# Four-layer scan and feed-forward model over gathered four-token context embeddings

A Trainium2 kernel in raw Bass, and a series of changes to it. Each change is traced through the code, then its result is given.

The kernel runs 16 sequences of 512 tokens through four layers and an output projection, in rounds of eight steps that carry two sequences each. Pool sums the rows of `ORDER` = 4 context positions by accumulating gathers, token rows into `G` and rows of the projected table `ptab` into `pacc`; for the first eight tiles this is done by `first_tokens` and `first_projected`. Vector, Scalar, Tensor and Pool share the norms, scans, feed-forward products and projection, while SP loads weights and stores results. Storage is reused: `w2` lies over `w1f`, and `weff`, `wof`, `bfs` and `bh` lie in `we`. Every hand-over between queues and DMAs is ordered by explicit semaphore counts.

## The inputs

The reference program's inputs, by name, type and shape:

~~~text
x: int32 [16, 512]
L0_tok_W: float32 [1024, 4100]
L0_tok_b: float32 [1024]
L0_attn_Win: float32 [128, 1024]
L0_attn_bin: float32 [128]
L0_attn_ln1_w: float32 [4, 128]
L0_attn_ln1_b: float32 [4, 128]
L0_attn_phz_re: float32 [4, 128]
L0_attn_phz_im: float32 [4, 128]
L0_attn_lc_re: float32 [4, 128]
L0_attn_lc_im: float32 [4, 128]
L0_attn_sc_lin: float32 [4, 128]
L0_attn_ln2_w: float32 [4, 128]
L0_attn_ln2_b: float32 [4, 128]
L0_attn_W1: float32 [4, 512, 128]
L0_attn_b1: float32 [4, 512]
L0_attn_W2: float32 [4, 128, 512]
L0_attn_b2: float32 [4, 128]
L0_attn_lnl_w: float32 [128]
L0_attn_lnl_b: float32 [128]
L0_attn_Wout: float32 [1024, 128]
L0_attn_bout: float32 [1024]
L0_ffn_W: float32 [1024, 1024]
L0_ffn_bias: float32 [1024]
L0_ffn_A: float32 [16, 16, 1024]
L0_ffn_Bf: float32 [16, 1024, 16]
L0_ffn_coeffs: float32 [16]
L0_ffn_scales: float32 [16]
~~~

## The kernel

This version passes the check below. Parts that the changes do not touch are left out, as marked.

~~~python
import concourse.bass as bass
from concourse import mybir
from contextlib import ExitStack
P = 128
ABSMAX = bass.bass_isa.ReduceOp.absmax
VOCAB, DIM, DFF, DEPTH = 1024, 128, 512, 4
NSEQ, SEQ = 16, 512
ORDER = 4
EXP = 16 * 16
TILES = NSEQ * SEQ // P
TPS = SEQ // P
STEPS = 2 * TPS
ROUNDS = NSEQ // 2
ROWS = ORDER * (VOCAB + 1)
EPS = 1e-5
ZUP = 256.0
WUP = 4096.0
PCOLS = {}
_at = 0
for _n, _w in (("ln1_w", 4), ("ln1_b", 4), ("phz_re", 4), ("phz_im", 4), ("lc_re", 4), ("lc_im", 4),
               ("sc_lin", 4), ("ln2_w", 4), ("ln2_b", 4), ("b2", 4), ("b1", 16), ("lnl_w", 1),
               ("lnl_b", 1), ("tok_b", 8), ("coeffs", 2), ("scales", 2)):
    PCOLS[_n] = (_at, _w)
    _at += _w
PWIDTH = _at
def program(nc, idx, tok_wt, tok_w, cols, tok_b, win, bin_, w1t, w2t, woutt, bout, ffn_wt, ffn_bias,
# ... lines 27 to 29 left out
    ALU, ACT, AX = mybir.AluOpType, mybir.ActivationFunctionType, mybir.AxisListType
    HV = VOCAB // 2
    VC = VOCAB // P
    FC = DFF // P
    KC = EXP // P
    ctx = ExitStack()
    with ctx:
        def sb(name, shape, dt=f32):
            return ctx.enter_context(nc.sbuf_tensor(name, shape, dt))
        def pb(name, shape, dt=f32):
            return ctx.enter_context(nc.psum_tensor(name, shape, dt))
        def sem(name):
            return ctx.enter_context(nc.semaphore(name))
        ident = sb("ident", [P, P])
        sc_parts = sb("sc_parts", [P, P], bf16)
        par = sb("par", [P, PWIDTH])
        idx_sb = sb("idx_sb", [P, TILES, ORDER], i32)
        idx_now = sb("idx_now", [P, ORDER], i32)
        idx_first = sb("idx_first", [P, STEPS, ORDER], i32)
        eps_t = sb("eps_t", [P, TPS])
        mhalf = sb("mhalf", [P, TPS])
        w1h = sb("w1h", [P, DEPTH * DFF], f16)
        w1l = sb("w1l", [P, DEPTH * DFF], f16)
        w2 = sb("w2", [P, DEPTH, FC, DIM])
        woh = sb("woh", [P, VOCAB], f16)
        wol = sb("wol", [P, VOCAB], f16)
        we = sb("we", [P, VC, 2, VOCAB], f16)
        bias_parts = sb("bias_parts", [P, VOCAB], bf16)
        cosT = sb("cosT", [P, DEPTH, SEQ])
# ... lines 59 to 63 left out
        G = sb("G", [P, STEPS, VOCAB])
# ... lines 65 to 78 left out
        AR = sb("AR", [P, 3 * VOCAB])
# ... lines 80 to 90 left out
        TC = pb("TC", [P, SEQ])
        TF = pb("TF", [P, SEQ])
        F1 = [pb("F1a", [P, SEQ]), pb("F1b", [P, SEQ])]
        FO = pb("FO", [P, VOCAB])
        FW = pb("FW", [P, VOCAB])
# ... lines 96 to 99 left out
        win_sb = conv[:, 4:6, :].rearrange("p a b -> p (a b)")
        winT = ezT[0][:, :, :].rearrange("p a b -> p (a b)").bitcast(f32).rearrange("p (v d) -> p v d", v=VC)
        w1f = w2[:, :, :, :].rearrange("p a b c -> p (a b c)")
        la = AR[:, 0:2 * VOCAB].rearrange("p (k i) -> p k i", k=KC)
        lb = [AR[:, 2 * VOCAB:3 * VOCAB], ezT[1][:, :, :].rearrange("p a b -> p (a b)").bitcast(f32)]
        wsum = [ezT[0][:, :, :].rearrange("p a b -> p (a b)").bitcast(f32), H1[:, STEPS - 1, :]]
        tmp = [conv[:, 2 * n:2 * n + 2, :].rearrange("p a b -> p (a b)").rearrange("p (l m) -> p l m", l=DEPTH) for n in range(2)]
        lnlb = lzf[:, :]
        weff = we[:, :, :, :].rearrange("p v h o -> p (v h o)").bitcast(f32).rearrange("p (v o) -> p v o", v=VC)
        wof, bfs, bh = weff[:, 0, :], weff[:, 1, :], weff[:, 2, 0:HV].bitcast(bf16)
        def S(n, w=DEPTH):
            return sm[:, n:n + w]
# ... lines 112 to 121 left out
        def pcol(name, n=0, w=1):
            return par[:, PCOLS[name][0] + n:PCOLS[name][0] + n + w]
        s_par, s_idx, s_rows, s_win, s_w1, s_wo, s_w2, s_weff, s_lora, s_bo = (
            sem(n) for n in ("par_in", "idx_in", "rows_in", "win_in", "w1_in", "wo_in", "w2_in",
                             "ffnw_in", "lora_in", "bout_in"))
# ... lines 127 to 142 left out
        s_lbs, s_lad, s_max, s_red = sem("lora_b_weighted"), sem("lora_added"), sem("wmax_part"), sem("wmax_all")
        s_hi, s_lo, s_whi, s_wlo = sem("w_hi"), sem("w_lo"), sem("dense_hi"), sem("dense_lo")
        s_fill = sem("g_filled")
        s_scaled = sem("w_scale")
        s_gT, s_gP = sem("g_token_sum"), sem("g_projected_sum")
        s_fT, s_fP = ([sem("first_%s_sum%d" % (n, q)) for q in range(2)] for n in ("token", "projected"))
        s_ix, s_mv = sem("idx_now_ready"), sem("h1_moved")
        i_st, i_mv, i_ve, i_rs, i_h = (sem("in_" + n) for n in ("stats", "meanvar", "vareps", "rstd", "h"))
# ... lines 151 to 160 left out
        def after(eng, s, v):
            if not (isinstance(v, int) and v <= 0):
                eng.wait_ge(s, v)
        def held(eng, v):
            return v if isinstance(v, int) else eng.to_reg(v)
        class Round:
            def __init__(self, p):
                n = p if isinstance(p, int) else 3
                self.p = p
                self.layers = n < ROUNDS
                self.first, self.n = n == 0, n
            def lora(self, k):
                return 2 * (k - 3) if self.first and 3 <= k < 3 + VC // 2 else None
            def ffn(self, k):
                return 0 <= STEPS * self.n + k - 1 < STEPS * ROUNDS
            def end(self, k):
                return self.n >= 1 and k < STEPS
            def end_mm(self, k):
                return 0 <= STEPS * (self.n - 1) + k - 1 < TILES
            def end_late(self, k):
                return 0 <= STEPS * (self.n - 1) + k - 2 < TILES
            def gather(self, k):
                return STEPS <= STEPS * self.n + 7 + k < TILES
            def stats(self, k):
                return STEPS <= STEPS * self.n + 6 + k < TILES
            def stats_at(self, k):
                return [n for n in ((0, 1), (), *((m,) for m in range(2, STEPS)))[k] if self.stats(n)] if k < STEPS else []
            def last(self, k):
                return k < 2 and self.n >= 1
            def steps(self):
                return STEPS + 2 if self.n == ROUNDS else STEPS
        def rounds(eng, body):
            body(Round(0))
            body(Round(1))
            with eng.Fori(2, ROUNDS - 1) as p:
                body(Round(p))
            body(Round(ROUNDS - 1))
            body(Round(ROUNDS))
        block = ctx.enter_context(nc.Block())
        @block.sync
        def _(sp):
            tokv = tok_w.rearrange("(v p) j -> p v j", p=P)
            def block_in(b):
                n = 512 if b < 8 else ROWS - 8 * 512
                for half in range(2):
                    if b >= 2:
                        sp.wait_ge(s_ptp, 2 * (b - 2) + half + 1)
                    sp.dma_start(wblk[b % 2][half][:, :, 0:n], tokv[:, 4 * half:4 * half + 4, 512 * b:512 * b + n]).then_inc(s_wblk[b % 2][half], 16)
            sp.dma_start(par[:, :], cols).then_inc(s_par, 16)
            sp.dma_start(win_sb, win).then_inc(s_win, 16)
            block_in(0)
            sp.dma_start(tokb_row[:, :], tok_b.partition_broadcast(P)).then_inc(s_tb, 16)
            sp.dma_start(idx_sb[:, :, :], idx).then_inc(s_idx, 16)
            sp.dma_start(bin_row[:, :], bin_.partition_broadcast(P)).then_inc(s_rows, 16)
            sp.dma_start(bfs, ffn_bias.partition_broadcast(P)).then_inc(s_bf, 16)
            sp.dma_start(w1f, w1t).then_inc(s_w1, 16)
            block_in(1)
            sp.dma_start(wof, woutt).then_inc(s_wo, 16)
            sp.dma_start(bo_row[:, :], bout.partition_broadcast(P)).then_inc(s_bo, 16)
            for b in range(2, 9):
                block_in(b)
            sp.wait_ge(s_fP[0], 16 * TPS * ORDER)
            sp.dma_start(la, lora_a).then_inc(s_lora, 16)
            for q in range(KC):
                sp.dma_start(lb[q], lora_bt[:, q, :]).then_inc(s_lora, 16)
            sp.wait_ge(s_lo, 1)
            sp.dma_start(w2[:, :, :, :], w2t).then_inc(s_w2, 16)
            sp.wait_ge(s_lo, 2)
            sp.wait_ge(s_fT[1], 16 * TPS * (ORDER - 1))
            sp.dma_start(weff[:, :, :], ffn_wt).then_inc(s_weff, 16)
            def body(r):
                for k in range(r.steps()):
                    if r.end_late(k):
                        tau = STEPS * (r.p - 1) + k - 2
                        sp.wait_ge(e_out, 2 * tau + 2)
                        sp.dma_start(out[bass.ds(tau * P, P), HV:VOCAB], oh[:, :]).then_inc(s_out_b, 16)
                    if r.end_mm(k):
                        tau = STEPS * (r.p - 1) + k - 1
                        sp.wait_ge(e_out, 2 * tau + 1)
                        sp.dma_start(out[bass.ds(tau * P, P), 0:HV], h2[(k - 1) % 2][:, 0:HV]).then_inc(s_out[(k - 1) % 2], 16)
            rounds(sp, body)
            sp.wait_ge(s_out[0], 16 * TILES // 2)
            sp.wait_ge(s_out[1], 16 * TILES // 2)
            sp.wait_ge(s_out_b, 16 * TILES)
            for b in range(2):
                sp.wait_ge(s_ptd[b], 64)
            sp.wait_ge(s_ptl, 16)
        @block.gpsimd
        def _(pool):
            nc.gpsimd.memset(ident[:, :], 0.0).then_inc(s_pl, 1)
            nc.gpsimd.memset(eps_t[:, :], EPS)
            nc.gpsimd.memset(mhalf[:, :], -0.5).then_inc(s_const, 1)
            pool.wait_ge(s_pl, 1)
            nc.gpsimd.affine_select(out=ident[:, :], in_=ident[:, :], compare_op=ALU.not_equal, fill=1.0, base=0,
                                    pattern=[[-1, P]], channel_multiplier=1).then_inc(s_const, 1)
            def gather_tok(slot, ix, k, done=s_gT):
                nc.gpsimd.indirect_dma_start(G[:, slot, :], None, tok_wt, bass.IndirectOffsetOnAxis(ap=ix[:, k:k + 1].bitcast(u32), axis=0),
                                             compute_op=ALU.add).then_inc(done, 16)
            def gather_proj(slot, ix, first, rows=ROWS, done=s_gP):
                nc.gpsimd.indirect_dma_start(pacc[:, slot, :], None, ptab[0:rows, :], bass.IndirectOffsetOnAxis(ap=ix.bitcast(u32), axis=0),
                                             compute_op=ALU.bypass if first else ALU.add).then_inc(done, 16)
            nc.gpsimd.memset(t4, 0.5).then_inc(s_pl, 1)
            pool.wait_ge(s_pl, 2)
            pool.wait_ge(s_dv, 1)
            nc.gpsimd.tensor_tensor(mag, mag2, t4, ALU.pow).then_inc(s_pmag, 1)
            pool.wait_ge(s_idx2, 4)
            nc.gpsimd.tensor_copy(idx_first[:, :, :], idx_sb[:, 0:STEPS, :]).then_inc(s_pl, 1)
            pool.wait_ge(s_pl, 3)
            def first_tokens(s, k):
                if k == 0:
                    pool.wait_ge(s_fill, TPS * (s + 1))
                after(pool, s_fT[s], 16 * TPS * k)
                for t in range(TPS * s, TPS * s + TPS):
                    gather_tok(t, idx_first[:, t, :], k, s_fT[s])
            def first_projected(s, k):
                last = ((k + 1) * (VOCAB + 1) - 1) // 512
                pool.wait_ge(s_ptd[0], 16 * min(last // 2 + 1, 4))
                pool.wait_ge(s_ptd[1], 16 * min((last + 1) // 2, 4))
                if last == 8:
                    pool.wait_ge(s_ptl, 16)
                after(pool, s_fP[s], 16 * TPS * k)
                for t in range(TPS * s, TPS * s + TPS):
                    gather_proj(t, idx_first[:, t, k:k + 1], k == 0, (k + 1) * (VOCAB + 1), s_fP[s])
            def rstd(n, tiles, mvsem, vesem, rssem, v, at=0):
                q = slice(at, at + tiles)
                pool.wait_ge(mvsem, v + 1)
                nc.gpsimd.tensor_tensor(ve[n][:, q], mv[n][:, q, 1], eps_t[:, 0:tiles], ALU.add).then_inc(vesem, 1)
                pool.wait_ge(vesem, v + 1)
                nc.gpsimd.tensor_tensor(rs[n][:, q], ve[n][:, q], mhalf[:, 0:tiles], ALU.pow).then_inc(rssem, 1)
            def first_projected_both(k):
                for s in range(2):
                    first_projected(s, k)
            first_tokens(0, 0)
            first_tokens(0, 1)
            first_tokens(0, 2)
            first_projected_both(0)
            first_tokens(0, 3)
            first_projected_both(1)
            for n in range(2):
                pool.wait_ge(s_max, n + 1)
                nc.gpsimd.partition_all_reduce(wmax[:, n + 1:n + 2], wmaxp[:, n + 1:n + 2], P, ABSMAX).then_inc(s_red, 1)
            first_projected(0, 2)
            for t in range(TPS):
                rstd("i", 1, i_mv, i_ve, i_rs, t, t)
            first_projected(0, 3)
            first_tokens(1, 0)
            first_projected(1, 2)
            def body(r):
                p = r.p
                for k in range(STEPS):
                    def gather_round(kk):
                        if not r.gather(k):
                            return
                        tau, slot = STEPS * p + 7 + k, (7 + k) % STEPS
                        before = held(pool, 64 * (tau - STEPS) + 16 * kk)
                        if kk > 0:
                            pool.wait_ge(s_const, 2)
                        after(pool, s_gT, before)
                        after(pool, s_gP, before)
                        if kk == 0:
                            nc.gpsimd.tensor_copy(idx_now[:, :], idx_sb[:, bass.ds(tau, 1), :].rearrange("p a b -> p (a b)")).then_inc(s_ix, 1)
                            filled, used = held(pool, tau + 1), held(pool, 2 * (p if k else p - 1) + slot // TPS + 1)
                            copied = held(pool, tau - STEPS + 1)
                            pool.wait_ge(s_const, 2)
                            pool.wait_ge(s_ix, copied)
                            pool.wait_ge(s_fill, filled)
                            pool.wait_ge(i_h, used)
                        gather_tok(slot, idx_now[:, :], kk)
                        gather_proj(slot, idx_now[:, kk:kk + 1], kk == 0)
                    if k == 0:
                        gather_round(0)
                    if r.first and k == 1:
                        for t in range(TPS, STEPS):
                            rstd("i", 1, i_mv, i_ve, i_rs, t, t)
                    if r.layers:
                        rstd("c", TPS, c_mv, c_ve, c_rs, STEPS * p + k)
                    if r.ffn(k):
                        rstd("f", TPS, f_mv, f_ve, f_rs, STEPS * p + k - 1)
                    if r.last(k):
                        rstd("l", TPS, l_mv, l_ve, l_rs, 2 * (p - 1) + k)
                    if k > 0:
                        gather_round(0)
                    if r.first and k == 0:
                        first_tokens(1, 1)
                        first_projected(1, 3)
                    if r.layers:
                        u, L = STEPS * p + k, k // 2
                        pool.wait_ge(c_x, u + 1)
                        after(pool, c_y, u)
                        nc.gpsimd.tensor_tensor(cxc, cx, cosT[:, L, :], ALU.mult).then_inc(c_rot, 1)
                        nc.gpsimd.tensor_tensor(cxs, cx, sinT[:, L, :], ALU.mult).then_inc(c_rot, 1)
                    gather_round(1)
                    if k == 0:
                        gather_round(2)
                    if r.end(k):
                        rstd("e", 1, e_mv, e_ve, e_rs, STEPS * (p - 1) + k)
                    if k > 0:
                        gather_round(2)
                    gather_round(3)
                    if r.first and k == 0:
                        first_tokens(1, 2)
                        first_tokens(1, 3)
                    if r.first and k == 2:
                        pool.wait_ge(s_max, 3)
                        nc.gpsimd.partition_all_reduce(dmax, dmaxp, P, ABSMAX).then_inc(s_red, 1)
                    for n in r.stats_at(k):
                        rstd("i", 1, i_mv, i_ve, i_rs, STEPS * p + 6 + n, (6 + n) % STEPS)
            rounds(pool, body)
        @block.scalar
        def _(act):
            act.wait_ge(s_winp, 1)
            nc.scalar.activation(winT.rearrange("p v d -> p (v d)"), FO[:, :], ACT.Copy).then_inc(s_winT, 1)
            act.wait_ge(s_pmag, 1)
            nc.scalar.activation(rad, mag, ACT.Tanh).then_inc(s_rad, 1)
            def fill(slot):
                nc.scalar.activation(G[:, slot, :], tokb_row[:, :], ACT.Copy).then_inc(s_fill, 1)
            act.wait_ge(s_tb, 16)
            for t in range(STEPS):
                fill(t)
            def high(dst, src, n):
                nc.scalar.activation(dst, src, ACT.Identity, scale=wsc[:, n:n + 1]).then_inc(s_hi, 1)
            def rows_copied(b):
                act.wait_ge(s_ptt, b + 1)
                if b >= 2:
                    act.wait_ge(s_ptd[b % 2], 16 * (b // 2))
                w = ROWS - 8 * 512
                if b < 8:
                    nc.scalar.activation(pt_rows[b % 2].rearrange("p t d -> p (t d)"), (TC, TF)[b % 2][:, :], ACT.Copy).then_inc(s_ptr, 1)
                    act.wait_ge(s_ptr, b + 1)
                    nc.scalar.dma_start(ptab[512 * b:512 * b + 512, :].rearrange("(t p) d -> p t d", p=P), pt_rows[b % 2]).then_inc(s_ptd[b % 2], 16)
                else:
                    nc.scalar.activation(pt_rows[0][0:w, 0, :], TC[0:w, 0:P], ACT.Copy).then_inc(s_ptr, 1)
                    act.wait_ge(s_ptr, 9)
                    nc.scalar.dma_start(ptab[8 * 512:ROWS, :], pt_rows[0][0:w, 0, :]).then_inc(s_ptl, 16)
            act.wait_ge(s_bp, 1)
            for b in range(9):
                n = 512 if b < 8 else ROWS - 8 * 512
                act.wait_ge(s_ptp, 2 * b + 2)
                if b >= 2:
                    act.wait_ge(s_ptt, b - 1)
                nc.scalar.activation(ptT[b % 2][:, 0:n], F1[b % 2][:, 0:n], ACT.Identity, bias=bp4).then_inc(s_pte, 1)
# ... lines 402 to 408 left out
            def dense_high(v):
                act.wait_ge(s_lad, v + 1)
                act.wait_ge(s_scaled, 3)
                nc.scalar.activation(we[:, v, 0, :], wsum[v % 2], ACT.Identity, scale=wsc[:, 0:1]).then_inc(s_whi, 1)
            def body(r):
                p = r.p
                for k in range(STEPS):
                    u, uf, tau, L, Lf = STEPS * p + k, STEPS * p + k - 1, STEPS * (p - 1) + k, k // 2, (k - 1) % STEPS // 2
                    if r.layers:
                        act.wait_ge(c_zT, u + 1)
                        after(act, c_yT, u)
                        nc.scalar.activation(cx, TC[:, :], ACT.Silu, bias=pcol("ln1_b", L), scale=pcol("ln1_w", L)).then_inc(c_x, 1)
                    if r.ffn(k):
                        act.wait_ge(f_zT, uf + 1)
                        after(act, f_f1, 4 * uf)
                        nc.scalar.activation(fzh[:, :], TF[:, :], ACT.Copy, scale=ZUP).then_inc(f_zh, 1)
                    if k > 0 and r.lora(k - 1) is not None:
                        dense_high(r.lora(k - 1) + 1)
                    if r.last(k):
                        act.wait_ge(l_zT, 2 * (p - 1) + k + 1)
                        if r.n >= 2:
                            act.wait_ge(e_wo, STEPS * (p - 2) + TPS * (k + 1))
                        nc.scalar.activation(lzh[k][:, :], TC[:, :], ACT.Copy, scale=ZUP).then_inc(l_zh, 1)
                    if r.ffn(k):
                        for c in range(FC):
                            act.wait_ge(f_f1, 4 * uf + c + 1)
                            after(act, f_f2, uf)
                            nc.scalar.activation(fg[:, c, :], F1[c % 2][:, :], ACT.Silu, bias=b1p[:, FC * Lf + c:FC * Lf + c + 1],
                                                 scale=wds[:, 1:2]).then_inc(f_g, 1)
                    def end_high():
                        act.wait_ge(e_T, tau + 1)
                        after(act, e_mm, 2 * tau - 2)
                        nc.scalar.activation(ezT[k % 2][:, 0, :], FW[:, :], ACT.Copy, scale=ZUP).then_inc(e_zh, 1)
                    if r.end(k) and k > 0:
                        end_high()
                    if r.ffn(k):
                        act.wait_ge(f_f2, uf + 1)
                        after(act, f_yT, uf)
                        if r.last(k):
                            act.wait_ge(l_zT, 2 * (p - 1) + k + 1)
                        nc.scalar.activation(fy[:, :], TF[:, :], ACT.Identity, bias=pcol("b2", Lf)).then_inc(f_y, 1)
                    if r.end(k) and k == 0:
                        end_high()
                    if r.lora(k) is not None:
                        dense_high(r.lora(k))
                    if r.n < ROUNDS - 1:
                        act.wait_ge(s_mv, u + 1)
                        fill(k)
            rounds(act, body)
        @block.tensor
        def _(pe):
            mm = nc.tensor.matmul
            def turn(dst, src, n):
                for t in range(n):
                    last = nc.tensor.transpose(dst[:, P * t:P * t + P], src[:, P * t:P * t + P], ident[:, :])
                return last
            pe.wait_ge(s_const, 2)
            pe.wait_ge(s_winc, 1)
            turn(FO, win_sb, VC).then_inc(s_winp, 1)
            pe.wait_ge(s_winT, 1)
            pe.wait_ge(s_par, 16)
            for v in range(VC):
                last = mm(TC[:, 0:1], winT[:, v, :], pcol("tok_b", v), start=v == 0, stop=v == VC - 1)
            last.then_inc(s_bpp, 1)
            pe.wait_ge(s_bp, 1)
# ... lines 474 to 485 left out
            def turn_block(b):
                pe.wait_ge(s_pte, b + 1)
                if b >= 2:
                    pe.wait_ge(s_ptr, b - 1)
                dst = (TC, TF)[b % 2]
                if b < 8:
                    turn(dst, ptT[b % 2], 4).then_inc(s_ptt, 1)
                else:
                    w = ROWS - 8 * 512
                    nc.tensor.transpose(dst[0:w, 0:P], ptT[b % 2][:, 0:w], ident[:, :]).then_inc(s_ptt, 1)
# ... lines 496 to 510 left out
            pe.wait_ge(s_ptr, 9)
            pe.wait_ge(s_lo, 2)
            def split3(dst, wh, wl, ah, al, start, stop):
                mm(dst, wh, ah, start=start, stop=False)
                mm(dst, wl, ah, start=False, stop=False)
                return mm(dst, wh, al, start=False, stop=stop)
            def lora(v):
                pe.wait_ge(s_lora, 16 * (1 + KC))
                pe.wait_ge(s_lbs, 1)
                after(pe, s_lad, v)
                for n in range(2):
                    for q in range(KC):
                        last = mm(FO[:, n * HV:n * HV + HV], la[:, q, P * v:P * v + P], lb[q][:, n * HV:n * HV + HV],
                                  start=q == 0, stop=q == KC - 1)
                last.then_inc(s_lom, 1)
            def body(r):
                p = r.p
                for k in range(STEPS + 1 if r.n == ROUNDS else STEPS):
                    u, uf, tau, Lf = STEPS * p + k, STEPS * p + k - 1, STEPS * (p - 1) + k, (k - 1) % STEPS // 2
                    def project():
                        s, t = k // TPS, k % TPS
                        pe.wait_ge(l_zl, 2 * (p - 1) + s + 1)
                        after(pe, e_zh, tau)
                        after(pe, e_zl, tau)
                        for n in range(2):
                            o = slice(n * HV, n * HV + HV)
                            mm(FW[:, o], lzh[s][:, P * t:P * t + P], woh[:, o], start=True, stop=False)
                            mm(FW[:, o], lzh[s][:, P * t:P * t + P], wol[:, o], start=False, stop=False)
                            last = mm(FW[:, o], lzl[s][:, P * t:P * t + P], woh[:, o], start=False, stop=True)
                        last.then_inc(e_wo, 1)
                    def z_conv():
                        pe.wait_ge(c_z, u + 1)
                        after(pe, c_h, u)
                        turn(TC, cz, TPS).then_inc(c_zT, 1)
                    def z_ffn():
                        pe.wait_ge(f_z, uf + 1)
                        after(pe, f_h, uf)
                        turn(TF, fz, TPS).then_inc(f_zT, 1)
                    def z_last():
                        v = 2 * (p - 1) + k
                        pe.wait_ge(l_z, v + 1)
                        if r.layers:
                            pe.wait_ge(c_x, u + 1)
                        elif k == 1:
                            pe.wait_ge(l_zl, v)
                        else:
                            pe.wait_ge(c_h, u)
                        turn(TC, fy, TPS).then_inc(l_zT, 1)
                    def end_half(n, v0=0, v1=VC):
                        tp = tau - 1
                        o = slice(n * HV, n * HV + HV)
                        if v0 == 0:
                            if n == 0:
                                if r.n == 1 and k == 1:
                                    pe.wait_ge(s_wlo, VC)
                                pe.wait_ge(e_zh, tp + 1)
                                pe.wait_ge(e_zl, tp + 1)
                            after(pe, e_out, 2 * tp - 1 + n)
                            mm(FO[:, o], sc_parts[:, :], bias_parts[:, o], start=True, stop=False)
                        for v in range(v0, v1):
# ... lines 571 to 573 left out
                            mm(FO[:, o], zh, we[:, v, 1, o], start=False, stop=False)
                            last = mm(FO[:, o], zl, we[:, v, 0, o], start=False, stop=v == VC - 1)
                        if v1 == VC:
                            last.then_inc(e_mm, 1)
                    def up(c):
                        after(pe, f_g, 4 * uf + c - 1)
                        w = slice(DFF * Lf + P * c, DFF * Lf + P * c + P)
                        split3(F1[c % 2][:, :], w1h[:, w], w1l[:, w], fzh[:, :], fzl[:, :], True, True).then_inc(f_f1, 1)
                    def z_end():
                        pe.wait_ge(e_z, tau + 1)
                        turn(FW, ez, VC).then_inc(e_T, 1)
                    def down(c):
                        pe.wait_ge(f_g, 4 * uf + c + 1)
                        return mm(TF[:, :], w2[:, Lf, c, :], fg[:, c, :], start=c == 0, stop=c == FC - 1)
                    if r.end(k) and k > 0:
                        project()
                    dense = r.end_mm(k)
                    if dense and r.last(k):
                        end_half(0, 0, VC // 2)
                    if r.layers:
                        z_conv()
                    if r.ffn(k):
                        z_ffn()
                    if dense:
                        end_half(0, VC // 2 if r.last(k) else 0)
                    if r.last(k):
                        z_last()
                    if r.lora(k) is not None:
                        lora(r.lora(k))
                    if r.first and k == 1:
                        pe.wait_ge(s_w2, 16)
                    if r.ffn(k):
                        pe.wait_ge(f_zl, uf + 1)
# ... lines 607 to 644 left out
        def _(dve):
            V = nc.vector
            done = [0]
            def chain(ins):
                done[0] += 1
                ins.then_inc(s_lo_chain, 1)
                dve.wait_ge(s_lo_chain, done[0])
# ... lines 652 to 660 left out
            dve.wait_ge(s_idx, 16)
            for k in range(ORDER):
                V.tensor_scalar(idx_sb[:, :, k], idx_sb[:, :, k], float(k * (VOCAB + 1)), None, ALU.add).then_inc(s_idx2, 1)
            dve.wait_ge(s_const, 2)
# ... lines 665 to 692 left out
            def scale(n):
                if n > 0:
                    dve.wait_ge(s_red, n)
                chain(V.tensor_scalar(wmax[:, n:n + 1], wmax[:, n:n + 1], 1e-30, None, ALU.max))
                chain(V.tensor_scalar(wds[:, n:n + 1], wmax[:, n:n + 1], 1.0 / (WUP * ZUP), None, ALU.mult))
                chain(V.reciprocal(wsc[:, n:n + 1], wmax[:, n:n + 1]))
                chain(V.tensor_scalar(wsc[:, n:n + 1], wsc[:, n:n + 1], WUP, None, ALU.mult))
                V.nop().then_inc(s_scaled, 1)
# ... lines 701 to 759 left out
            def normalise(n, dst, hs):
                for t in range(TPS):
                    last = V.tensor_scalar(dst[:, P * t:P * t + P], hs(t), mv[n][:, t, 0:1], rs[n][:, t:t + 1],
                                           ALU.subtract, ALU.mult)
                return last
            def tile_stats(slot, tau):
                if isinstance(tau, int) and tau < STEPS:
                    dve.wait_ge(s_fT[tau // TPS], 16 * TPS * ORDER)
                else:
                    dve.wait_ge(s_gT, 64 * (tau - STEPS) + 64)
# ... lines 770 to 780 left out
            dve.wait_ge(s_hi, 1)
            V.scalar_tensor_tensor(out=w1l[:, :], in0=w1f, scalar=wsc[:, 1:2], in1=w1h[:, :], op0=ALU.mult, op1=ALU.subtract).then_inc(s_lo, 1)
            dve.wait_ge(s_hi, 2)
            V.scalar_tensor_tensor(out=wol[:, :], in0=wof, scalar=wsc[:, 2:3], in1=woh[:, :], op0=ALU.mult, op1=ALU.subtract).then_inc(s_lo, 1)
            for b in range(2):
                dve.wait_ge(s_ptd[b], 64)
            dve.wait_ge(s_ptl, 16)
            def body(r):
                p = r.p
                for k in range(r.steps()):
# ... lines 791 to 797 left out
                    if layers and k < 2:
                        v = 2 * p + k
                        if r.first:
                            dve.wait_ge(s_fP[k], 16 * TPS * ORDER)
                        else:
                            dve.wait_ge(s_gP, 64 * (TPS * v + TPS - STEPS))
# ... lines 804 to 834 left out
                    def low_halves(f, l):
                        if f and ffn:
                            dve.wait_ge(f_zh, uf + 1)
                            after(dve, f_f1, 4 * uf)
                            V.scalar_tensor_tensor(out=fzl[:, :], in0=TF[:, :], scalar=ZUP, in1=fzh[:, :],
                                                   op0=ALU.mult, op1=ALU.subtract).then_inc(f_zl, 1)
                        if l and r.last(k):
                            dve.wait_ge(l_zh, 2 * (p - 1) + k + 1)
                            V.scalar_tensor_tensor(out=lzl[k][:, :], in0=TC[:, :], scalar=ZUP, in1=lzh[k][:, :],
                                                   op0=ALU.mult, op1=ALU.subtract).then_inc(l_zl, 1)
                    if r.end_late(k):
                        te = tau - 2
                        dve.wait_ge(e_mm, 2 * te + 2)
                        after(dve, s_out_b, 16 * te)
                        V.scalar_tensor_tensor(out=oh[:, :], in0=FO[:, HV:VOCAB], scalar=wds[:, 0:1], in1=h2[k % 2][:, HV:VOCAB],
                                               op0=ALU.mult, op1=ALU.add).then_inc(e_out, 1)
                    def end_sum():
                        dve.wait_ge(e_wo, tau + 1)
                        if not (r.n == 1 and k < 2):
                            dve.wait_ge(s_out[k % 2], 16 * ((STEPS // 2) * (p - 1) + k // 2))
                            dve.wait_ge(e_out, 2 * tau - 2)
                        dve.wait_ge(s_mv, tau + 1)
                        V.scalar_tensor_tensor(out=h2[k % 2], in0=FW[:, :], scalar=wds[:, 2:3], in1=H1[:, k, :],
                                               op0=ALU.mult, op1=ALU.add).then_inc(e_h2, 1)
                        dve.wait_ge(e_h2, tau + 1)
                        norm_stats("e", lambda t: h2[k % 2], 1, VOCAB, e_st, e_mv, tau)
                    def end_z():
                        dve.wait_ge(e_rs, tau + 1)
                        after(dve, e_T, tau)
                        V.tensor_scalar(ez, h2[k % 2], mv["e"][:, 0, 0:1], rs["e"][:, 0:1], ALU.subtract, ALU.mult).then_inc(e_z, 1)
                    def end_low():
                        dve.wait_ge(e_zh, tau + 1)
                        V.scalar_tensor_tensor(out=ezT[k % 2][:, 1, :], in0=FW[:, :], scalar=ZUP, in1=ezT[k % 2][:, 0, :],
                                               op0=ALU.mult, op1=ALU.subtract).then_inc(e_zl, 1)
                    def move():
                        if r.first and k == STEPS - 1:
                            dve.wait_ge(s_wlo, VC)
                        V.tensor_tensor(H1[:, k, :], G[:, k, :], bo_row[:, :], ALU.add).then_inc(s_mv, 1)
                    def scans():
                        rb = rad[:, L:L + 1].to_broadcast([P, SEQ])
                        for n, (src, dst, u0) in enumerate(((cxc, cur, u0r), (cxs, cui, u0i))):
                            dve.wait_ge(c_rot, 2 * u + n + 1)
                            V.tensor_tensor_scan(dst, rb, src, u0[:, L:L + 1], ALU.mult, ALU.add).then_inc(c_scan, 1)
                    def back():
                        for n, (src, dst, tab) in enumerate(((cur, cxc, cosT), (cui, cxs, sinT))):
                            dve.wait_ge(c_scan, 2 * u + n + 1)
                            V.scalar_tensor_tensor(out=dst, in0=src, scalar=pcol("sc_lin", L), in1=tab[:, L, :],
                                                   op0=ALU.mult, op1=ALU.mult).then_inc(c_prod, 1)
                        dve.wait_ge(c_prod, 2 * u + 2)
                        V.tensor_tensor(cy, cxc, cxs, ALU.add).then_inc(c_y, 1)
                    def lora_sum(v):
                        dve.wait_ge(s_weff, 16)
                        dve.wait_ge(s_lom, v + 1)
                        after(dve, s_wlo, v - 1)
                        V.tensor_tensor(wsum[v % 2], weff[:, v, :], FO[:, :], ALU.add).then_inc(s_lad, 1)
                    def lora_low(v):
                        dve.wait_ge(s_whi, v + 1)
                        V.scalar_tensor_tensor(out=we[:, v, 1, :], in0=wsum[v % 2], scalar=wsc[:, 0:1], in1=we[:, v, 0, :],
                                               op0=ALU.mult, op1=ALU.subtract).then_inc(s_wlo, 1)
                    def largest():
                        if k == 0:
                            dve.wait_ge(s_lora, 16 * (1 + KC))
                            for q in range(KC):
                                chain(V.tensor_scalar(lb[q], lb[q], lw[:, q:q + 1], None, ALU.mult))
                            V.nop().then_inc(s_lbs, 1)
                            chain(V.tensor_reduce(dmaxp[:, 1:2], la, AX.XY, ALU.max, apply_absolute_value=True))
                            for q in range(KC):
                                chain(V.tensor_reduce(wpart[:, q:q + 1], lb[q], AX.X, ALU.max, apply_absolute_value=True))
                            chain(V.tensor_tensor(dmaxp[:, 2:3], wpart[:, 0:1], wpart[:, 1:2], ALU.max))
                        else:
                            dve.wait_ge(s_weff, 16)
                            for q in (2 * k - 2, 2 * k - 1):
                                chain(V.tensor_reduce(wpart[:, q:q + 1], weff[:, 2 * q:2 * q + 2, :], AX.XY, ALU.max, apply_absolute_value=True))
                        if k == 2:
                            V.tensor_reduce(dmaxp[:, 0:1], wpart, AX.X, ALU.max, apply_absolute_value=True).then_inc(s_max, 1)
                    def dense_scale():
                        dve.wait_ge(s_red, 3)
                        chain(V.tensor_tensor(t1[:, 0:1], dmax[:, 1:2], dmax[:, 2:3], ALU.mult))
                        chain(V.scalar_tensor_tensor(out=wmax[:, 0:1], in0=t1[:, 0:1], scalar=float(EXP), in1=dmax[:, 0:1], op0=ALU.mult, op1=ALU.add))
                        scale(0)
                        b3 = sparts[:, 3:4].bitcast(bf16)[:, 0:1]
                        chain(V.tensor_scalar(sparts[:, 0:1], wsc[:, 0:1], ZUP, None, ALU.mult))
                        for q in range(3):
                            chain(V.tensor_copy(b3, sparts[:, 0:1]))
                            if q == 0:
                                chain(V.tensor_tensor(sparts[:, 1:2], b3, smask[:, 0:1], ALU.mult))
                            else:
                                chain(V.tensor_tensor(sparts[:, 2:3], b3, smask[:, q:q + 1], ALU.mult))
                                chain(V.tensor_tensor(sparts[:, 1:2], sparts[:, 1:2], sparts[:, 2:3], ALU.add))
                            if q < 2:
                                chain(V.tensor_tensor(sparts[:, 0:1], sparts[:, 0:1], b3, ALU.subtract))
                        chain(V.tensor_copy(sc_parts[:, :], sparts[:, 1:2].to_broadcast([P, P])))
                    def out_half():
                        tp = tau - 1
                        dve.wait_ge(e_mm, 2 * tp + 1)
                        hb = h2[(k - 1) % 2][:, 0:HV]
                        V.scalar_tensor_tensor(out=hb, in0=FO[:, 0:HV], scalar=wds[:, 0:1], in1=hb, op0=ALU.mult, op1=ALU.add).then_inc(e_out, 1)
                    def conv_sum():
                        dve.wait_ge(c_yT, u + 1)
                        V.tensor_tensor(flat(hc), flat(hc), TC[:, :], ALU.add).then_inc(c_h, 1)
                    def ffn_sum():
                        dve.wait_ge(f_yT, uf + 1)
                        V.tensor_tensor(fy[:, :] if Lf == DEPTH - 1 else flat(hf), flat(hf), TF[:, :], ALU.add).then_inc(f_h, 1)
                    if end and k == 0:
                        low_halves(True, False)
                        if layers:
                            scans()
                        low_halves(False, True)
                        if layers:
                            back()
# ... lines 945 to 993 left out
def kernel(x, L0_tok_W, L0_tok_b, L0_attn_Win, L0_attn_bin, L0_attn_ln1_w, L0_attn_ln1_b, L0_attn_phz_re,
# ... lines 995 to 1002 left out
    xs = a(x)
    ctxs = np.stack([np.pad(xs, ((0, 0), (s, 0)), constant_values=VOCAB)[:, :SEQ] for s in range(ORDER - 1, -1, -1)], -1)
    idx = c(ctxs.reshape(TILES, P, ORDER).transpose(1, 0, 2))
    per_ch = lambda v, n: a(v).reshape(n, P).T
    parts = {
# ... lines 1008 to 1017 left out
    arrays = {
        "idx": idx, "tok_wt": c(a(L0_tok_W).T), "tok_w": c(a(L0_tok_W)), "cols": cols, "tok_b": c(a(L0_tok_b)),
        "win": c(a(L0_attn_Win)), "bin": c(a(L0_attn_bin)),
        "w1t": c(W1.transpose(2, 0, 1).reshape(P, DEPTH * DFF)),
        "w2t": c(a(L0_attn_W2).transpose(0, 2, 1).reshape(DEPTH, DFF // P, P, DIM).transpose(2, 0, 1, 3)),
        "woutt": c(a(L0_attn_Wout).T), "bout": c(a(L0_attn_bout)), "ffn_wt": chunks(a(L0_ffn_W).T), "ffn_bias": c(a(L0_ffn_bias)),
        "lora_a": chunks(a(L0_ffn_A).reshape(EXP, VOCAB)),
        "lora_bt": chunks(c(a(L0_ffn_Bf).transpose(0, 2, 1)).reshape(EXP, VOCAB)),
    }
    nc = bacc.Bacc("TRN2", target_bir_lowering=False, num_devices=1)
    args = [nc.dram_tensor(n, v.shape, mybir.dt.from_np(v.dtype), kind="ExternalInput").ap() for n, v in arrays.items()]
    out = nc.dram_tensor("out", (NSEQ * SEQ, VOCAB), mybir.dt.float32, kind="ExternalOutput").ap()
    ptab = nc.dram_tensor("ptab", (ROWS, DIM), mybir.dt.float32, kind="Internal").ap()
# ... lines 1031 to 1034 left out
~~~

## The check

Each version is built for the chip and then run in the instruction-level simulator with its race detector on. The run must end, and the outputs must be finite and agree with the reference within bounds. A version can fail by a data race (a PSUM bank conflict among them), a semaphore race, a deadlock, NaN or inf, wrong values, a read of memory that it has not written, or a refusal by the build. The simulator fills memory that was never written with NaN and refuses most reads of bytes that still belong to an earlier tile.

## Change 1, to the kernel above

~~~diff
--- before.py
+++ after.py
@@ -220,6 +220,9 @@
             for b in range(2, 9):
                 block_in(b)
             sp.wait_ge(s_fP[0], 16 * TPS * ORDER)
+            sp.wait_ge(s_lo, 1)
+            sp.dma_start(w2[:, :, :, :], w2t).then_inc(s_w2, 16)
+            sp.wait_ge(s_fT[1], 16 * TPS * 2)
             sp.dma_start(la, lora_a).then_inc(s_lora, 16)
             for q in range(KC):
                 sp.dma_start(lb[q], lora_bt[:, q, :]).then_inc(s_lora, 16)
~~~

The sync queue now waits on `s_lo`, issues a load of `w2` and waits for `s_fT[1]` at `16 * TPS * 2` before loading `la` and `lb`, with the later lines unchanged. Two things are to be checked: whether every write of `w2` is ordered against the reads in `down`, and whether `first_tokens(1, 1)` can be reached without anything that waits on `s_lora`.

`w2` shares its storage with `w1f`, and Vector's first `s_lo` increment comes from the instruction that reads `w1f` for `w1l`. Either load alone is therefore safe behind `sp.wait_ge(s_lo, 1)`. The diff leaves the later `sp.dma_start(w2[:, :, :, :], w2t).then_inc(s_w2, 16)` in place, so SP issues the load twice and `s_w2` rises to 32. Between the two, SP waits for `s_fT[1]` and `s_lo`, never for `s_w2`. The Trainium skill's DMA page says that two DMAs on one queue are not ordered in their writes without a wait on the first one's full increment. The second write of `w2` races with the first.

Both copies carry equal bytes. Yet `pe.wait_ge(s_w2, 16)` before `down` can now be filled by increments of both loads while a share is missing. That fault needs the second load in flight, so the clash of writes is met first.

`first_tokens(1, 1)` sits in Pool's step 0 behind `c_mv` at 1 and `s_fT[1]` at 64. Pool's queue holds no wait on `s_lora` there and none on `s_w2`, so SP's wait for `s_fT[1]` does not keep the two loads of `w2` apart.

Verdict: it fails with a data race.

Result: the version failed with a data race.

~~~text
RaceCondition: Single-core race (core 0)
WRITE(w2) without proper synchronization with prior op WRITE(w2) that updates w2_in to 16, but this WRITE only waited on w2_in >= 0. Both are SDMA packets (numbered per (queue, engine) ring, over the whole run, in the order their producers registered them): prior is packets on HWDGE queue of SP (qSPDynamicHW) engines 0,1,2,3,4,5,6,7,8,9,10,11,12,13,14,15 (#27 on engine 0); current is packets on HWDGE queue of SP (qSPDynamicHW) engines 0,1,2,3,4,5,6,7,8,9,10,11,12,13,14,15 (#31 on engine 0): same ring (engine 0), but no packet from #27 up to (not including) #31 carries DMB or WB, and a bit on t [cut]
[cut]
~~~

## Change 2, to the kernel above

~~~diff
--- before.py
+++ after.py
@@ -220,14 +220,16 @@
             for b in range(2, 9):
                 block_in(b)
             sp.wait_ge(s_fP[0], 16 * TPS * ORDER)
+            sp.wait_ge(s_lo, 1)
+            sp.dma_start(w2[:, :, :, :], w2t).then_inc(s_w2, 16)
+            sp.wait_ge(s_fT[1], 16 * TPS * 2)
             sp.dma_start(la, lora_a).then_inc(s_lora, 16)
             for q in range(KC):
                 sp.dma_start(lb[q], lora_bt[:, q, :]).then_inc(s_lora, 16)
-            sp.wait_ge(s_lo, 1)
-            sp.dma_start(w2[:, :, :, :], w2t).then_inc(s_w2, 16)
             sp.wait_ge(s_lo, 2)
-            sp.wait_ge(s_fT[1], 16 * TPS * (ORDER - 1))
-            sp.dma_start(weff[:, :, :], ffn_wt).then_inc(s_weff, 16)
+            sp.wait_ge(s_fT[1], 16 * TPS * ORDER)
+            for v in range(0, VC, 2):
+                sp.dma_start(weff[:, v:v + 2, :], ffn_wt[:, v:v + 2, :]).then_inc(s_weff, 16)
             def body(r):
                 for k in range(r.steps()):
                     if r.end_late(k):
@@ -299,12 +301,12 @@
             for n in range(2):
                 pool.wait_ge(s_max, n + 1)
                 nc.gpsimd.partition_all_reduce(wmax[:, n + 1:n + 2], wmaxp[:, n + 1:n + 2], P, ABSMAX).then_inc(s_red, 1)
+            first_tokens(1, 0)
             first_projected(0, 2)
             for t in range(TPS):
                 rstd("i", 1, i_mv, i_ve, i_rs, t, t)
             first_projected(0, 3)
-            first_tokens(1, 0)
-            first_projected(1, 2)
+            first_tokens(1, 1)
             def body(r):
                 p = r.p
                 for k in range(STEPS):
@@ -341,8 +343,7 @@
                     if k > 0:
                         gather_round(0)
                     if r.first and k == 0:
-                        first_tokens(1, 1)
-                        first_projected(1, 3)
+                        first_projected(1, 2)
                     if r.layers:
                         u, L = STEPS * p + k, k // 2
                         pool.wait_ge(c_x, u + 1)
@@ -359,6 +360,7 @@
                     gather_round(3)
                     if r.first and k == 0:
                         first_tokens(1, 2)
+                        first_projected(1, 3)
                         first_tokens(1, 3)
                     if r.first and k == 2:
                         pool.wait_ge(s_max, 3)
@@ -902,7 +904,7 @@
                                 chain(V.tensor_reduce(wpart[:, q:q + 1], lb[q], AX.X, ALU.max, apply_absolute_value=True))
                             chain(V.tensor_tensor(dmaxp[:, 2:3], wpart[:, 0:1], wpart[:, 1:2], ALU.max))
                         else:
-                            dve.wait_ge(s_weff, 16)
+                            dve.wait_ge(s_weff, 16 * VC // 2)
                             for q in (2 * k - 2, 2 * k - 1):
                                 chain(V.tensor_reduce(wpart[:, q:q + 1], weff[:, 2 * q:2 * q + 2, :], AX.XY, ALU.max, apply_absolute_value=True))
                         if k == 2:
~~~

The change loads `w2` before `la`, splits the `weff` load into four DMAs under changed `s_fT[1]` waits, and reorders the second sequence's gathers. Two things are to be checked: whether the gathers behind each `s_fT[1]` threshold can issue without needing the load it holds back, and whether every read of `weff`, in `largest` and `lora_sum`, is ordered after all four DMAs on `s_weff`.

Each `first_tokens(1, k)` call adds 64 to `s_fT[1]`. SP reaches its wait for 128 after `s_fP[0]` stands at 256, so `first_projected(0, 3)` is issued and Pool's waits on `s_max` and `i_mv` ahead of it are past. `first_tokens(1, 1)` comes next and waits only for 64, which the issued `first_tokens(1, 0)` supplies. The 256 before `weff` needs positions 2 and 3, issued in Pool's step 0 behind `c_mv` and `c_x` at 1 and `s_fP[1]` at 128 and 192. Waits on `s_weff` begin in `largest` at k = 1, so neither threshold needs the load behind it.

`range(0, VC, 2)` gives four loads over rows 0 to 7, raising `s_weff` to 64. `largest` waits for `16 * VC // 2` = 64. `lora_sum` keeps 16, but it also waits for `s_lom`, which Tensor's `lora` counts from k = 3, behind `z_conv`. Step 3's `rstd("c", ...)` follows Pool's wait for `s_max` at 3, counted by `largest` at k = 2. Vector has passed 64 by then, so all rows have landed.

Verdict: it passes the check.

Result: the version passed the check.

## Change 3, on top of change 2

This one passes the check and is taken as given; later changes start from it.

~~~diff
--- before.py
+++ after.py
@@ -885,7 +885,7 @@
                         dve.wait_ge(c_prod, 2 * u + 2)
                         V.tensor_tensor(cy, cxc, cxs, ALU.add).then_inc(c_y, 1)
                     def lora_sum(v):
-                        dve.wait_ge(s_weff, 16)
+                        dve.wait_ge(s_weff, 16 * VC // 2)
                         dve.wait_ge(s_lom, v + 1)
                         after(dve, s_wlo, v - 1)
                         V.tensor_tensor(wsum[v % 2], weff[:, v, :], FO[:, :], ALU.add).then_inc(s_lad, 1)
~~~

## Change 4, on top of change 3

~~~diff
--- before.py
+++ after.py
@@ -306,7 +306,8 @@
             for t in range(TPS):
                 rstd("i", 1, i_mv, i_ve, i_rs, t, t)
             first_projected(0, 3)
-            first_tokens(1, 1)
+            first_tokens(1, 0)
+            first_projected(1, 2)
             def body(r):
                 p = r.p
                 for k in range(STEPS):
~~~

Before its `body`, the Pool queue now issues `first_tokens(1, 0)` and `first_projected(1, 2)` where it issued `first_tokens(1, 1)`. Two things are to be checked: whether each of the `ORDER` positions is added exactly once into the second sequence's slots of `G` and `pacc`, and whether successive accumulating gathers into one slot are kept apart by the waits on `s_fT[1]` and `s_fP[1]`.

The version it starts from already has `first_tokens(1, 0)` behind the two all-reduces and `first_projected(1, 2)` in step 0 of `body`; both stay. Slots 4 to 7 of `G` thus receive position 0 twice and position 1 never, and the same slots of `pacc` receive position 2 twice. These sums are wrong, but that shows only when outputs are compared; an unordered access is met earlier.

The repeated `first_tokens(1, 0)` has no wait on `s_fT[1]`, as its count is 0. `first_projected(0, 3)` between the two calls waits for `s_fP[0]` at 192, which counts gathers issued after the first call. The Trainium skill's DMA page lets an increment land only after that engine's earlier writes, so `G` is kept apart.

Both `first_projected(1, 2)` calls wait for `s_fP[1]` at 16 * 4 * 2 = 128, which positions 0 and 1 supply. The first call's four gathers would raise it to 192, and only `rstd("c", ...)` stands between. The second call therefore reads and adds into `pacc` while those writes can be in flight: a data race, and on a chip an addition can be lost.

Verdict: it fails with a data race.

Result: the version failed with a data race.

~~~text
RaceCondition: Single-core race (core 0)
READ(pacc) without proper synchronization with prior op WRITE(pacc) that updates first_projected_sum1 to 144, but this READ only waited on first_projected_sum1 >= 128. Both are SDMA packets (numbered per (queue, engine) ring, over the whole run, in the order their producers registered them): prior is packets on SWDGE queue 0 (qPoolDynamic) engines 0,1,2,3,4,5,6,7,8,9,10,11,12,13,14,15 (#48 on engine 0); current is packets on SWDGE queue 0 (qPoolDynamic) engines 0,1,2,3,4,5,6,7,8,9,10,11,12,13,14,15 (#52 on engine 0): same ring (engine 0), but no packet from #48 up to (not including) #52 carrie [cut]
[cut]
~~~
